# A change to a kernel

A Trainium2 kernel in raw Bass. Each change is traced through the code before it is run; then its result is given, and at the end why.

## The inputs

From the reference program:

~~~python
kernel_name = 'mk_adj_preln_d4_adj_r2_de0d44'
~~~

The reference program's inputs, by name, type and shape:

~~~text
x: float32 [2048, 256]
adj: float32 [2048, 2048]
L0_gnn_weight: float32 [256, 256]
L0_gnn_bias: float32 [256]
L2_gnn_W: float32 [256, 1024]
L2_gnn_a: float32 [4, 512, 1]
L3_gnn_weight: float32 [256, 256]
~~~

## The kernel

This version passes the check below. Parts that the changes do not touch are left out, as marked.

~~~python
from contextlib import ExitStack
import concourse.bass as bass
from concourse import mybir
F32 = mybir.dt.float32
F16 = mybir.dt.float16
ALU = mybir.AluOpType
ACT = mybir.ActivationFunctionType
AX_X = mybir.AxisListType.X
RMAX = bass.bass_isa.ReduceOp.max
P = 128
KB = 1024
ADJ_SCALE = 256.0
H_SCALE = 16.0
W_SCALE = 16.0
P_SCALE = 4096.0
LN_EPS = 1e-5
NORM_EPS = 1e-12
SLOPE = 0.01
def gnn_stack(nc, x_d, adj_d, w0_d, b0_d, w2_d, a2_d, w3_d, out_d):
    N, D = x_d.shape
    NB = N // P
    DC = D // P
    HEADS = a2_d.shape[0]
    HD = HEADS * D
    DE = D + 1
    DS = D + 2
    QB = 4
    NQ = NB // QB
    HALF = N // 2
    HBK = NB // 2
    TG = 4
    SLOTS = 7
    HALVES = 2 * NB
    XP = NB // 4
# ... lines 35 to 37 left out
    nat_dram = nc.dram_tensor("adj_parts", (NB * P, 2, N), F16, kind="Internal").ap()
    adjt_dram = nc.dram_tensor("adj_t", (NB, P, N), F32, kind="Internal").ap()
    u_dram = nc.dram_tensor("u_rows", (NB, HEADS, P), F32, kind="Internal").ap()
    with ExitStack() as ctx:
        def sb(name, shape, dt):
            return ctx.enter_context(nc.sbuf_tensor(name, shape, dt))
        def sem(name):
            return ctx.enter_context(nc.semaphore(name))
# ... lines 46 to 51 left out
        stats = sb("stats", [P, NB, 6], F32)
        mean_var = sb("mean_var", [P, NB, 2], F32)
        var_eps = sb("var_eps", [P, NB], F32)
        rstd = sb("rstd", [P, NB], F32)
# ... lines 56 to 75 left out
        ARENA = 184 * KB + 512
        arena = sb("arena", [P, ARENA // 4], F32)
        def view(off, shape, dt):
            size = 4 if dt == F32 else 2
            n = 1
            for s in shape:
                n *= s
            words = (n * size + 3) // 4
            v = arena[:, off // 4:off // 4 + words]
            if dt == F16:
                v = v.bitcast(F16)
            if len(shape) == 1:
                return v
            names = " ".join("abcd"[:len(shape)])
            return v.rearrange(f"p ({names}) -> p {names}", **{"abcd"[k]: s for k, s in enumerate(shape)})
        nat = view(0, [NB, 2, NB, P], F16)
        G0 = 128 * KB
        g_hi = view(G0, [NB, D], F16)
        g_lo = view(G0 + 8 * KB, [NB, D], F16)
        w0_f = view(G0, [DC, D], F32)
        w0_hi = view(G0 + 2 * KB, [DC, D], F16)
        w0_lo = view(G0 + 3 * KB, [DC, D], F16)
        w3_f = view(G0, [DC, D], F32)
        w3_s = view(G0 + 4 * KB, [DC, D], F16)
        h0_n = view(160 * KB, [2, D], F32)
        b0_bc = view(183 * KB, [D], F32)
        h0_t = view(G0 + 5 * KB, [3, 2 * DC, P], F16)
        H1 = 144 * KB
        hw = view(H1, [NB, D], F32)
        h1_hi = view(H1, [NB, DS], F16)
        h1_lo = view(H1 + NB * DS * 2, [NB, D], F16)
        STG = 162 * KB
        slots = [view(STG + 4 * KB * k, [HALF], F32) for k in range(5)] + [view(G0 + (12 - 4 * k) * KB, [HALF], F32) for k in range(2)]
        LN = 178 * KB
        ln_relu = view(LN, [2, D], F32)
        nat_max = view(LN + 2 * KB, [N], F16)
        HT = HEADS * NB * DS * 2
        H2T = 2 * HT + 48 * KB
# ... lines 114 to 129 left out
        PR = 2 * HT
# ... lines 131 to 133 left out
        U = PR + 16 * KB
# ... lines 135 to 148 left out
        turn_l2 = [view(RING3 + off, [2, QB, TG * P], F16) for off in (8 * KB, 16 * KB)]
        adjt_early = [view(RING3 + 8 * KB * (k + 1), [N], F32) for k in range(2)]
        COUNTS = (1, 2, 6, 7, 8, 11, 12)
        FILLS = (3, 4, 8, 9, 11, 13)
        HIGHS = (4, 6, 9, 10, 13)
        LOWS = (5, 7, 10, 12, 14)
        MAXIMA = 3
        AHEAD = 5
        DMA_ROWS = ()
        PE_ROWS = [t for t in range(AHEAD, NB) if t not in DMA_ROWS]
        WIDEN_AFTER = {0: (6,), 1: (7,), 3: (8,), 4: (9, 10), 5: (11,), 7: (12,), 8: (13, 14), 9: (15,)}
        SENT = ((0, 1), (1, 3), (3, 5), (5, 8), (8, 11), (11, NB))
        CHAIN0 = 2
        CHAIN1 = 3
        EARLY = 4
        E_EARLY = 8
        ACC = (3, 4, 5)
        ACC0 = (0, 2, 6, 7)
        HEAD_BANK = (4, 0)
        HT_RING = 7
        def adjt_slot(i):
            if i < 2:
                return adjt_early[i].rearrange("p (g m) -> p g m", g=QB)
            g = TG * ((i - 2) % 4)
            return e_in[:, :, g:g + TG, :].rearrange("p r j n -> p r (j n)")
        H0_BANK = (0, 1, 6)
        DINV_PIECES = ((0, 1), (1, 4), (4, 9), (9, NB))
        def inc_slot(t):
            return t % 2 if t < 4 else (t - 2) % 3
        def inc_use(t):
            return sum(inc_slot(k) == inc_slot(t) for k in range(t + 1))
        def inc_last(t):
            return max(k for k in range(t) if inc_slot(k) == inc_slot(t))
        def row_slot(t):
            return 2 + (4 * t) // 3
        ps = ctx.enter_context(nc.psum_tensor("ps", [P, 8, 512], F32))
        def ps16(bank):
            return ps[:, bank, :].bitcast(F16)
# ... lines 187 to 194 left out
        nat_sent = [sem(f"nat_sent{k}") for k in range(6)]
        bias_in = sem("bias_in")
        bias_added = sem("bias_added")
        nat_hi_done = sem("nat_hi_done")
        nat_lo_done = sem("nat_lo_done")
# ... lines 200 to 210 left out
        w0_lo_done = sem("w0_lo_done")
        normed = sem("normed")
        h0_hi_done = sem("h0_hi_done")
        h0_lo_done = sem("h0_lo_done")
# ... lines 215 to 224 left out
        dl = sem("dl")
        ve1 = sem("ve1")
        rs1 = sem("rs1")
        relu1 = sem("relu1")
        h1_hi_done = sem("h1_hi_done")
        h1_lo_done = sem("h1_lo_done")
# ... lines 231 to 302 left out
        def _(sp):
            def load_half(n):
                sp.dma_start(slots[n % SLOTS], adj_rows[n // 2][:, (n % 2) * HALF:(n % 2 + 1) * HALF]
                             ).then_inc(slot_in[n % SLOTS], 16)
            def load_x(p):
                sp.dma_start(x[:, XP * p:XP * p + XP, :], x_rows[:, XP * p:XP * p + XP, :]).then_inc(x_in[p], 16)
            for p in range(4):
                load_x(p)
            sp.dma_start(w0_f, w0_d.rearrange("(c p) d -> p c d", p=P)).then_inc(w0_in, 16)
            for n in range(SLOTS):
                load_half(n)
            for n in range(SLOTS, HALVES):
                sp.wait_ge(nat_lo_done, n - SLOTS + 1)
                load_half(n)
                if n == SLOTS + 4:
                    sp.wait_ge(w0_lo_done, 1)
                    sp.dma_start(w3_f, w3_d.rearrange("(c p) d -> p c d", p=P)).then_inc(w3_in, 16)
                    sp.dma_start(b0_bc, b0_d.partition_broadcast(P)).then_inc(bias_in, 16)
            def load_rows(t):
                sp.dma_start(rows[inc_slot(t)], adj_rows[t]).then_inc(rows_in[inc_slot(t)], 16)
            def reload_rows(t):
                sp.wait_ge(filled, inc_last(t) + 1)
                load_rows(t)
            def turn_inc(t):
                sp.wait_ge(inc_lo_done, t + 1)
                for part in range(2):
                    sp.dma_start_transpose(out=inc_parts[t % AHEAD][:, part, :, :], in_=inc_nat[t % 2][:, part, :]
                                           ).then_inc(inc_in[t % AHEAD], 16)
            def turn_adj(n, part):
                q, g = n // TG, n % TG
                if n >= 2 and part == 0:
                    sp.wait_ge(wide[(n - 2) % TG], 16 * ((n - 2) // TG + 1))
                slot = (turn_l1 if q == 0 else turn_l2)[n % 2]
                sp.dma_start_transpose(out=slot[:, part, :, :],
                                       in_=nat_dram[TG * P * g:TG * P * (g + 1), part, QB * P * q:QB * P * (q + 1)]
                                       ).then_inc(turned[n % 2], 16)
            sp.wait_ge(nat_lo_done, HALVES)
            for t in range(2):
                load_rows(t)
            reload_rows(2)
            reload_rows(3)
            sp.wait_ge(y_ps, 6)
            sp.wait_ge(max_made, 7)
            sp.wait_ge(nat_sent[3], 48)
            load_rows(4)
            sp.wait_ge(nat_sent[2], 32)
            turn_inc(0)
            sp.wait_ge(y_ps, 8)
            sp.wait_ge(max_made, 9)
            turn_inc(1)
            reload_rows(5)
            reload_rows(6)
            sp.wait_ge(y_ps, 10)
            sp.wait_ge(max_made, 11)
            sp.wait_ge(nat_sent[4], 48)
            sp.dma_start(w2_f, w2_d.rearrange("(c p) m -> p c m", p=P)).then_inc(w2_in, 16)
            sp.dma_start(a_bc, a2_d.rearrange("h e o -> (h e o)").partition_broadcast(P)
                         ).then_inc(w2_in, 16)
            sp.wait_ge(nat_sent[5], 80)
            for t in range(2, AHEAD):
                sp.wait_ge(y_ps, 10 + t)
                sp.wait_ge(max_made, 11 + t)
                turn_inc(t)
                if t == 2:
                    reload_rows(7)
            reload_rows(8)
            for k in range(5):
                sp.wait_ge(nat_sent[k], 16 * (SENT[k][1] - SENT[k][0]))
            sp.wait_ge(inc_in[4], 32)
            turn_adj(0, 0)
            reload_rows(9)
            turn_adj(0, 1)
            sp.wait_ge(inc_in[3], 32)
            turn_adj(1, 0)
            reload_rows(10)
            turn_adj(1, 1)
            reload_rows(11)
            reload_rows(12)
            turn_adj(2, 0)
            reload_rows(13)
            turn_adj(2, 1)
            reload_rows(14)
            turn_adj(3, 0)
            reload_rows(15)
            turn_adj(3, 1)
            def load_e(q):
                for g in range(NB // TG):
                    sp.wait_ge(wide[g], 16 * (q + 1))
                    if q > 0:
                        sp.wait_ge(p_done, (q - 1) * HEADS * NB + (HEADS - 1) * NB + TG * (g + 1))
                    for r in range(QB):
                        sp.dma_start(e_in[:, r, TG * g:TG * g + TG, :].rearrange("p j n -> p (j n)"),
                                     adjt_dram[QB * q + r][:, TG * g * P:(TG * g + TG) * P]
                                     ).then_inc(e_loaded[g], 16)
            sp.wait_ge(l1_ps, NB)
            load_e(0)
# ... lines 399 to 401 left out
            for h in range(HEADS):
                sp.dma_start(u_bc[:, h, :].rearrange("p (t n) -> p t n", t=NB),
                             u_dram[:, h, :].partition_broadcast(P)).then_inc(u_in[h], 16)
            sp.wait_ge(ht_ps, 2 * NB)
            for q in range(1, NQ):
# ... lines 407 to 412 left out
            def load_adjt(i):
                k = (i - 2) % 4
                sp.dma_start(adjt_slot(i), adjt_dram[i].rearrange("p (g m) -> p g m", g=QB)
                             ).then_inc(adjt_in[k], 16)
# ... lines 417 to 419 left out
            def store_out(t):
                sp.wait_ge(o_done, t + 1)
                sp.dma_start(out_rows[t], x[:, t, :]).then_inc(out_sent, 16)
# ... lines 423 to 429 left out
            sp.wait_ge(out_sent, 16 * NB)
        @block.gpsimd
        def _(pool):
            nc.gpsimd.memset(ident[:, :], 0.0).then_inc(ident_zero, 1)
            nc.gpsimd.memset(ones16[:, :], 1.0).then_inc(consts, 1)
            nc.gpsimd.memset(neg_half[:, :], -0.5).then_inc(consts, 1)
            pool.wait_ge(ident_zero, 1)
            nc.gpsimd.affine_select(out=ident[:, :], in_=ident[:, :], compare_op=ALU.not_equal, fill=1.0,
                                    base=0, pattern=[[-1, P]], channel_multiplier=1).then_inc(ident_zero, 1)
            pool.wait_ge(ident_zero, 2)
            nc.gpsimd.tensor_copy(ident16[:, :], ident[:, :]).then_inc(consts, 1)
            nc.gpsimd.memset(zero16[:, :], 0.0).then_inc(consts, 1)
            pool.wait_ge(consts, 4)
            for t in range(NB):
                if t % XP == 0:
                    p = t // XP
                    pool.wait_ge(stats_done, p + 1)
                    nc.gpsimd.tensor_tensor(rstd[:, XP * p:XP * p + XP], var_eps[:, XP * p:XP * p + XP],
                                            neg_half[:, XP * p:XP * p + XP], ALU.pow).then_inc(rstd_done, 1)
                    pool.wait_ge(rstd_done, p + 1)
                if t >= 2:
                    pool.wait_ge(h0_t_ps, t - 1)
                nc.gpsimd.tensor_scalar(h0_n[:, t % 2, :], x[:, t, :], mean_var[:, t, 0:1], rstd[:, t:t + 1],
                                        ALU.subtract, ALU.mult).then_inc(normed, 1)
            pool.wait_ge(bias_in, 16)
            for t in range(NB):
                pool.wait_ge(normed, t + 1)
                nc.gpsimd.tensor_tensor(x[:, t, :], x[:, t, :], b0_bc, ALU.add).then_inc(bias_added, 1)
            pool.wait_ge(deg_copied, 1)
            for lo, hi in DINV_PIECES:
                nc.gpsimd.tensor_tensor(dinv_in[:, lo:hi], deg[:, lo:hi], neg_half[:, lo:hi], ALU.pow
                                        ).then_inc(dinv_done, 1)
            def inverse_root1(t):
                pool.wait_ge(dl, CHAIN0 * (t + 1))
                if t >= 2:
                    pool.wait_ge(h1_lo_done, t - 1)
                nc.gpsimd.tensor_scalar(ln_relu[:, t % 2, :], x[:, t, :], mean_var[:, t % 2, 0:1], 0.0, ALU.subtract,
                                        ALU.max).then_inc(relu1, 1)
                pool.wait_ge(ve1, t + 1)
                nc.gpsimd.tensor_tensor(rstd[:, t:t + 1], var_eps[:, t:t + 1], neg_half[:, 0:1], ALU.pow
                                        ).then_inc(rs1, 1)
            def inverse_root2(t):
                pool.wait_ge(ve2, t + 1)
                nc.gpsimd.tensor_tensor(row_n[:, t % 2, 2:3], row_n[:, t % 2, 1:2], neg_half[:, 0:1], ALU.pow
                                        ).then_inc(rs2, 1)
            def inverse_count(t):
                pool.wait_ge(counted, t + 1)
                nc.gpsimd.tensor_scalar(cnt[:, t:t + 1], cnt[:, t:t + 1], NORM_EPS ** 2, None, ALU.max
                                        ).then_inc(floored, 1)
                pool.wait_ge(floored, t + 1)
                nc.gpsimd.tensor_tensor(c_row[:, t:t + 1], cnt[:, t:t + 1], neg_half[:, 0:1], ALU.pow
                                        ).then_inc(c_done, 1)
            def wide_rows(n):
                q, g = n // TG, n % TG
                return adjt_dram[QB * q:QB * (q + 1), :, TG * P * g:TG * P * (g + 1)].rearrange("r p m -> p r m")
            def turned_slot(n):
                return (turn_l1 if n < QB else turn_l2)[n % 2]
            def widen_high(n):
                pool.wait_ge(turned[n % 2], 32 * (n // 2 + 1))
                nc.gpsimd.dma_start(wide_rows(n), turned_slot(n)[:, 0, :, :]).then_inc(wide_hi, 16)
            def add_low(n):
                pool.wait_ge(wide_hi, 16 * (n + 1))
                nc.gpsimd.dma_start(wide_rows(n), turned_slot(n)[:, 1, :, :], accum_op=ALU.add
                                    ).then_inc(wide[n % TG], 16)
            for t in range(NB):
                inverse_root1(t)
                if t - 1 in COUNTS:
                    inverse_count(COUNTS.index(t - 1))
            for t in range(NB):
                if t >= 1:
                    inverse_root2(t - 1)
                if 2 <= t and t + 5 < NB:
                    inverse_count(t + 5)
                if t == 5:
                    widen_high(0)
                if t == 6:
                    add_low(0)
                    widen_high(1)
                if t == 7:
                    add_low(1)
                if t == 9:
                    widen_high(2)
                if t == 10:
                    add_low(2)
                    widen_high(3)
                if t == 11:
                    add_low(3)
            inverse_root2(NB - 1)
            pool.wait_ge(amax_part, 1)
            nc.gpsimd.partition_all_reduce(amax[:, 1:2], amax[:, 0:1], P, RMAX).then_inc(amax_all, 1)
            for n in range(QB, QB + 2):
                widen_high(n)
                add_low(n)
            for group in range(NQ * HEADS - 1):
                q = group // HEADS
                pool.wait_ge(head_scaled, (group + 1) * QB)
                nc.gpsimd.dma_start(x[:, QB * q:QB * (q + 1), :], head_out[:, :, :], accum_op=ALU.add
                                    ).then_inc(head_added, 16)
                for n in WIDEN_AFTER.get(group, ()):
# ... lines 529 to 531 left out
        def _(pe):
            mm = nc.tensor.matmul
            pe.wait_ge(consts, 4)
            def turn_w3():
                pe.wait_ge(w3_signed, 1)
                for c in range(DC):
                    for oc in range(DC):
                        ins = nc.tensor.transpose(ps16(5)[:, (c * DC + oc) * P:(c * DC + oc + 1) * P],
                                                  w3_s[:, oc, c * P:(c + 1) * P], ident16[:, :])
                ins.then_inc(w3_t_ps, 1)
            def degrees(n):
                j, s = n // 2, n % 2
                pe.wait_ge(nat_lo_done, n + 1)
                for a in range(s * HBK, (s + 1) * HBK):
                    for part in range(2):
                        ins = mm(ps[:, 4, a:a + 1], nat[:, a, part, j, :], ones16[:, 0:1], start=False,
                                 stop=(j == NB - 1 and part == 1), skip_group_check=True)
                return ins
            def h0_transposes(t):
                pe.wait_ge(normed, t + 1)
                if t >= 3:
                    pe.wait_ge(h0_lo_done, t - 2)
                for c in range(DC):
                    ins = nc.tensor.transpose(ps[:, H0_BANK[t % 3], c * P:(c + 1) * P],
                                              h0_n[:, t % 2, c * P:(c + 1) * P],
                                              ident[:, :])
                ins.then_inc(h0_t_ps, 1)
            def h0_products(t):
                b = t % 2
                pe.wait_ge(h0_lo_done, t + 1)
                if t == 0:
                    pe.wait_ge(w0_lo_done, 1)
# ... lines 564 to 575 left out
            def unread(count):
                for k in range(count):
                    mm(ps[:, 7, :].rearrange("p (a n) -> p a n", a=4), ones16[:, :], nat[:, 0:4, 0, 0, :],
                       start=True, stop=True)
# ... lines 580 to 592 left out
            def layer0(t):
                if t >= 4:
                    pe.wait_ge(y_taken, t - 3)
                bank = ACC0[t % 4]
                for j in range(NB):
                    mm(ps[:, bank, 0:D], nat[:, t, 0, j, :], g_hi[:, j, :], start=(j == 0), stop=False)
                    mm(ps[:, bank, 0:D], nat[:, t, 0, j, :], g_lo[:, j, :], start=False, stop=False)
                    ins = mm(ps[:, bank, 0:D], nat[:, t, 1, j, :], g_hi[:, j, :], start=False,
                             stop=(j == NB - 1))
                ins.then_inc(y_ps, 1)
# ... lines 603 to 626 left out
            def products1(t, g):
# ... lines 628 to 637 left out
                for a in range(TG):
                    j = TG * g + a
                    if t == 0:
                        pe.wait_ge(h1_lo_done, j + 1)
                    s, e = (j == 0), (j == NB - 1)
                    mm(ps[:, bank, 0:DE], parts[:, 0, j, :], h1_hi[:, j, 0:DE], start=s, stop=False)
# ... lines 644 to 647 left out
            def h2_transposes(t):
                b = t % 2
                pe.wait_ge(h2_hi_done, t + 1)
                pe.wait_ge(h2_lo_done, t + 1)
                if t >= 1:
                    pe.wait_ge(h2_t_done, t)
                for part, src in enumerate((h2_hi, h2_lo)):
                    for c in range(DC):
                        ins = nc.tensor.transpose(ps16(6)[:, (part * DC + c) * P:(part * DC + c + 1) * P],
                                                  src[:, b, c * P:(c + 1) * P], ident16[:, :])
                ins.then_inc(h2_t_ps, 1)
            def scores(t):
                pe.wait_ge(h2_t_done, t + 1)
                n = 0
                for ha, wb in ((0, wa_hi), (0, wa_lo), (1, wa_hi)):
                    for c in range(DC):
                        ins = mm(ps[:, 7, t * 2 * HEADS:(t + 1) * 2 * HEADS],
                                 h2_t[:, ha * DC + c, t * P:(t + 1) * P], wb[:, c, :], start=(n == 0),
                                 stop=(n == 5), skip_group_check=True)
                        n += 1
                ins.then_inc(sd_ps, 1)
# ... lines 669 to 684 left out
            def ht_block(t, halves=(0, 1)):
                for half in halves:
                    k = 2 * t + half
                    if k >= HT_RING:
                        pe.wait_ge(ht_lo_done, 2 * (k - HT_RING) + 2)
                    n = 0
                    for ha, wb in ((0, w2_hi), (0, w2_lo), (1, w2_hi)):
                        for c in range(DC):
                            ins = mm(ps[:, k % HT_RING, :], h2_t[:, ha * DC + c, t * P:(t + 1) * P],
                                     wb[:, c, 512 * half:512 * half + 512], start=(n == 0), stop=(n == 5))
                            n += 1
                    ins.then_inc(ht_ps, 1)
# ... lines 697 to 758 left out
            def binary_turn(q, pair, bank, ba):
                pe.wait_ge(ba_done, QB * q + 2 * pair + 2)
                for k in range(2 * DC):
                    ins = nc.tensor.transpose(ps16(bank)[:, k * P:(k + 1) * P],
                                              ba[:, 2 * pair + k // DC, (k % DC) * P:(k % DC + 1) * P],
                                              ident16[:, :])
                ins.then_inc(ba_t_ps, 1)
            def binary_product(q, pair, bank, bat):
                pe.wait_ge(ba_t_done, 2 * q + pair + 1)
                for k in range(2 * DC):
                    ins = mm(ps[:, bank, (k // DC) * D:(k // DC + 1) * D], bat[:, pair, k, :],
                             bw_t[:, k % DC, :], start=(k % DC == 0), stop=(k % DC == DC - 1))
                ins.then_inc(xw_ps, 1)
            def quarter(q, first):
                for head in range(HEADS):
                    head_products(q, head, first)
            for q in range(NQ):
                quarter(q, q == 0)
            def layer3_products(i, blocks):
                k, bank = (4 + i) % 8, 4 + i % 4
                for j in blocks:
                    mm(ps[:, bank, 0:D], at3[:, k, 0, j, :], xw[:, j, :], start=(j == 0), stop=False)
                    ins = mm(ps[:, bank, 0:D], at3[:, k, 1, j, :], xw[:, j, :], start=False, stop=(j == NB - 1))
                return ins
# ... lines 783 to 805 left out
        def _(act):
            copy = ACT.Copy
            def adj_high(n):
                j, s = n // 2, n % 2
                act.wait_ge(slot_in[n % SLOTS], 16 * (n // SLOTS + 1))
                nc.scalar.activation(nat[:, s * HBK:(s + 1) * HBK, 0, j, :],
                                     slots[n % SLOTS].rearrange("p (a n) -> p a n", a=HBK), copy,
                                     scale=ADJ_SCALE).then_inc(nat_hi_done, 1)
            def h0_high(t):
                act.wait_ge(h0_t_ps, t + 1)
                if t >= 3:
                    act.wait_ge(hw_ps, t - 2)
                nc.scalar.activation(h0_t[:, t % 3, 0:DC, :].rearrange("p a n -> p (a n)"),
                                     ps[:, H0_BANK[t % 3], 0:D], ACT.Relu).then_inc(h0_hi_done, 1)
            def hw_copy(t):
                act.wait_ge(hw_ps, t + 1)
                nc.scalar.activation(hw[:, t, :], ps[:, 2 + t % 2, 0:D], copy,
                                     scale=1.0 / (H_SCALE * W_SCALE)).then_inc(hw_done, 1)
# ... lines 824 to 837 left out
            def send_nat(k):
                lo, hi = SENT[k]
                for b in range(lo, hi):
                    nc.scalar.dma_start(nat_dram[b * P:(b + 1) * P], nat[:, b, :, :, :].rearrange("p a j n -> p a (j n)")
                                        ).then_inc(nat_sent[k], 16)
# ... lines 843 to 855 left out
            def h1_high(t):
                act.wait_ge(relu1, t + 1)
                act.wait_ge(rs1, t + 1)
                nc.scalar.activation(h1_hi[:, t, 0:D], ln_relu[:, t % 2, :], copy, scale=rstd[:, t:t + 1]
                                     ).then_inc(h1_hi_done, 1)
# ... lines 861 to 873 left out
            def h2_high(t):
                b = t % 2
                act.wait_ge(relu2, t + 1)
                act.wait_ge(rs2, t + 1)
                nc.scalar.activation(h2_hi[:, b, :], h2_relu[:, b, :], copy, scale=row_n[:, b, 2:3]
                                     ).then_inc(h2_hi_done, 1)
            def h2_turned(t):
                act.wait_ge(h2_t_ps, t + 1)
                nc.scalar.activation(h2_t[:, :, t * P:(t + 1) * P],
                                     ps16(6)[:, 0:2 * DC * P].rearrange("p (a n) -> p a n", a=2 * DC), copy
                                     ).then_inc(h2_t_done, 1)
            def part_high(t, g):
                n = 4 * PE_ROWS.index(t) + g
                act.wait_ge(t_ps, n + 1)
                if g == 0:
                    act.wait_ge(l1_ps, t - AHEAD + 1)
                nc.scalar.activation(inc_parts[t % AHEAD][:, 0, TG * g:TG * g + TG, :].rearrange("p j n -> p (j n)"),
                                     ps[:, n % 3, :], copy, scale=ADJ_SCALE).then_inc(part_hi_done, 1)
            def sign(t):
                act.wait_ge(rows_in[inc_slot(t)], 16 * inc_use(t))
                if t == 0:
                    act.wait_ge(y_ps, 1)
                    act.wait_ge(max_made, 2)
                    act.wait_ge(nat_sent[0], 16)
                if t >= 2:
                    act.wait_ge(filled, t - 1)
                nc.scalar.activation(mask[:, t % 2, :], rows[inc_slot(t)], ACT.Sign).then_inc(signed, 1)
            def count(t):
                act.wait_ge(signed, t + 1)
                nc.scalar.activation(mask[:, t % 2, :], mask[:, t % 2, :], ACT.Relu, accum_out=cnt[:, t:t + 1]
                                     ).then_inc(counted, 1)
# ... lines 905 to 934 left out
            def exp_adj(q, j):
                if j % TG == 0:
                    act.wait_ge(e_loaded[j // TG], 16 * QB * (q + 1))
                nc.scalar.activation(e_in[:, :, j, :], e_in[:, :, j, :], ACT.Exp, bias=amax[:, 2:3],
                                     scale=1.0 / ADJ_SCALE
                                     ).then_inc(e_exp, 1)
# ... lines 941 to 953 left out
            def ht_high(t):
                for h in range(HEADS):
                    act.wait_ge(ht_ps, 2 * t + h // 2 + 1)
                    nc.scalar.activation(ht_hi[:, h, t, 0:D],
                                         ps[:, (2 * t + h // 2) % HT_RING, (h % 2) * D:(h % 2 + 1) * D], copy,
                                         scale=vp_j[:, t, h:h + 1]).then_inc(ht_hi_done, 1)
# ... lines 960 to 966 left out
            def first_high(j):
                act.wait_ge(p_done, j + 1)
                nc.scalar.activation(p_hi[:, j, :], prob[:, j, :], copy).then_inc(p_hi_done, 1)
# ... lines 970 to 978 left out
            def scale_head(group, b, r):
                if r == 0:
                    act.wait_ge(inv_done, group + 1)
                    if group > 0:
                        act.wait_ge(head_added, 16 * group)
                nc.scalar.activation(head_out[:, r, :], ps[:, HEAD_BANK[b] + r, 0:D], copy,
                                     scale=inv_l[:, b, r:r + 1]).then_inc(head_scaled, 1)
            def hold(r, k):
                nc.scalar.activation(held_act[:, 2 * r + k:2 * r + k + 1], neg_half[:, 0:1], copy)
# ... lines 988 to 1006 left out
            def binary_turned(q, pair, bat, bank=0):
                act.wait_ge(ba_t_ps, 2 * q + pair + 1)
                nc.scalar.activation(bat[:, pair, :, :].rearrange("p k n -> p (k n)"),
                                     ps16(bank + pair)[:, 0:2 * DC * P], copy).then_inc(ba_t_done, 1)
            def binary_out(q, pair, bank=2):
                act.wait_ge(xw_ps, 2 * q + pair + 1)
                nc.scalar.activation(xw[:, QB * q + 2 * pair:QB * q + 2 * pair + 2, :].rearrange("p t d -> p (t d)"),
                                     ps[:, bank + pair, :], copy, scale=1.0 / ADJ_SCALE).then_inc(xw_done, 1)
# ... lines 1015 to 1089 left out
        def _(dve):
            v = nc.vector
            made = [0]
            def hold(k):
                v.memset(held[:, k:k + 1], 0.0)
            def link(ins):
                made[0] += 1
                ins.then_inc(dv, 1)
                dve.wait_ge(dv, made[0])
            def sign_w3():
                dve.wait_ge(w3_in, 16)
                link(v.tensor_scalar(w3_s, w3_f, 0.0, None, ALU.is_lt))
                v.scalar_tensor_tensor(w3_s, w3_f, 0.0, w3_s, ALU.is_gt, ALU.subtract).then_inc(w3_signed, 1)
            def x_stats(p):
                dve.wait_ge(x_in[p], 16)
                for t in range(XP * p, XP * p + XP):
                    ins = v.bn_stats(stats[:, t, :], x[:, t, :])
                link(ins)
                for t in range(XP * p, XP * p + XP):
                    ins = v.bn_aggr(mean_var[:, t, :], stats[:, t, :])
                link(ins)
                v.tensor_scalar(var_eps[:, XP * p:XP * p + XP], mean_var[:, XP * p:XP * p + XP, 1], LN_EPS,
                                H_SCALE ** -2, ALU.add, ALU.mult).then_inc(stats_done, 1)
            def adj_low(n):
                j, s = n // 2, n % 2
                dve.wait_ge(nat_hi_done, n + 1)
                v.scalar_tensor_tensor(nat[:, s * HBK:(s + 1) * HBK, 1, j, :],
                                       slots[n % SLOTS].rearrange("p (a n) -> p a n", a=HBK), ADJ_SCALE,
                                       nat[:, s * HBK:(s + 1) * HBK, 0, j, :], ALU.mult, ALU.subtract
                                       ).then_inc(nat_lo_done, 1)
            def h0_low(t):
                dve.wait_ge(h0_hi_done, t + 1)
                v.scalar_tensor_tensor(h0_t[:, t % 3, DC:2 * DC, :].rearrange("p a n -> p (a n)"),
                                       ps[:, H0_BANK[t % 3], 0:D], 0.0,
                                       h0_t[:, t % 3, 0:DC, :].rearrange("p a n -> p (a n)"), ALU.max, ALU.subtract
                                       ).then_inc(h0_lo_done, 1)
            for p in range(4):
                x_stats(p)
            for n in range(HALVES):
                adj_low(n)
                if n == 4:
                    dve.wait_ge(w0_hi_done, 1)
                    v.scalar_tensor_tensor(w0_lo, w0_f, W_SCALE, w0_hi, ALU.mult, ALU.subtract
                                           ).then_inc(w0_lo_done, 1)
                if n == SLOTS + 11:
# ... lines 1135 to 1138 left out
            dve.wait_ge(deg_done, 1)
            v.tensor_scalar(deg[:, :], ps[:, 4, 0:NB], 2.0 ** -16, None, ALU.mult).then_inc(deg_copied, 1)
            dve.wait_ge(hw_done, NB)
            for t in range(NB):
                dve.wait_ge(g_hi_done, t + 1)
                v.scalar_tensor_tensor(g_lo[:, t, :], hw[:, t, :], dinv_in[:, t:t + 1], g_hi[:, t, :],
                                       ALU.mult, ALU.subtract).then_inc(g_lo_done, 1)
            dve.wait_ge(dinv_done, len(DINV_PIECES))
            v.tensor_scalar(dinv_out[:, :], dinv_in[:, :], 2.0 ** -16, None, ALU.mult).then_inc(dinv_scaled, 1)
            dve.wait_ge(dinv_scaled, 1)
            dve.wait_ge(g_lo_done, NB)
            v.memset(h1_hi[:, :, D:DE], H_SCALE).then_inc(ones_col, 1)
            dve.wait_ge(bias_added, NB)
            v.memset(nat_max, 0.0).then_inc(max_made, 1)
            def h1_low(t, b):
                dve.wait_ge(h1_hi_done, t + 1)
                v.scalar_tensor_tensor(h1_lo[:, t, :], ln_relu[:, b, :], rstd[:, bass.ds(t, 1)],
                                       h1_hi[:, t, 0:D], ALU.mult, ALU.subtract).then_inc(h1_lo_done, 1)
            def maxima(t):
                dve.wait_ge(max_made, t + 1)
                v.tensor_tensor(nat_max, nat_max, nat[:, t, 0, :, :].rearrange("p a n -> p (a n)"), ALU.max
                                ).then_inc(max_made, 1)
            def layer0(t):
                b = t % 2
                dve.wait_ge(y_ps, t + 1)
                v.scalar_tensor_tensor(x[:, t, :], ps[:, ACC0[t % 4], 0:D], dinv_out[:, t:t + 1], x[:, t, :],
                                       ALU.mult, ALU.add).then_inc(y_taken, 1)
                if t >= 1:
                    h1_low(t - 1, 1 - b)
                dve.wait_ge(y_taken, t + 1)
                hold(0 + 2 * b)
                v.bn_stats(stats[:, b, :], x[:, t, :]).then_inc(dl, 1)
                dve.wait_ge(dl, CHAIN0 * t + 1)
                hold(1 + 2 * b)
                v.bn_aggr(mean_var[:, b, :], stats[:, b, :]).then_inc(dl, 1)
                dve.wait_ge(dl, CHAIN0 * t + 2)
                v.tensor_scalar(var_eps[:, t:t + 1], mean_var[:, b, 1:2], LN_EPS, H_SCALE ** -2,
                                ALU.add, ALU.mult).then_inc(ve1, 1)
            def w2_a(c, heads):
                for h in heads:
                    for side in range(2):
                        k = side * HEADS + h
                        v.tensor_tensor_reduce(wa_junk[2 * h + side], w2_f[:, c, h * D:(h + 1) * D],
                                               a_bc[:, (2 * h + side) * D:(2 * h + side + 1) * D],
                                               W_SCALE, 0.0, ALU.mult, ALU.add, wa[:, c, k:k + 1]
                                               ).then_inc(wa_part, 1)
            def w2_a_parts():
                dve.wait_ge(wa_part, 4 * HEADS)
                link(v.tensor_copy(wa_hi[:, :, :], wa[:, :, :]))
                v.tensor_tensor(wa_lo[:, :, :], wa[:, :, :], wa_hi[:, :, :], ALU.subtract).then_inc(wa_done, 1)
            def fill(t):
                dve.wait_ge(c_done, t + 1)
                if t < 2:
                    dve.wait_ge(nat_sent[1], 32)
                if t - 2 in PE_ROWS:
                    dve.wait_ge(t_ps, 4 * PE_ROWS.index(t - 2) + 4)
                v.scalar_tensor_tensor(inc[:, t % 2, :], mask[:, t % 2, :], c_row[:, t:t + 1], rows[inc_slot(t)],
                                       ALU.mult, ALU.add).then_inc(filled, 1)
            def part_low(t, g):
                n = 4 * PE_ROWS.index(t) + g
                dve.wait_ge(part_hi_done, n + 1)
                v.scalar_tensor_tensor(inc_parts[t % AHEAD][:, 1, TG * g:TG * g + TG, :].rearrange("p j n -> p (j n)"),
                                       ps[:, n % 3, :], ADJ_SCALE,
                                       inc_parts[t % AHEAD][:, 0, TG * g:TG * g + TG, :].rearrange("p j n -> p (j n)"),
                                       ALU.mult, ALU.subtract).then_inc(part_lo_done, 1)
            def inc_low(t):
                dve.wait_ge(inc_hi_done, t + 1)
                v.scalar_tensor_tensor(inc_nat[t % 2][:, 1, :], inc[:, t % 2, :], ADJ_SCALE, inc_nat[t % 2][:, 0, :],
                                       ALU.mult, ALU.subtract).then_inc(inc_lo_done, 1)
            for t in range(MAXIMA):
                maxima(t)
            for t in range(NB):
                if t + MAXIMA < NB:
                    maxima(t + MAXIMA)
                layer0(t)
                if t in FILLS:
                    fill(FILLS.index(t))
                if t in LOWS:
                    inc_low(LOWS.index(t))
            h1_low(NB - 1, 1)
            def after(t, k, ins):
                ins.then_inc(dm, 1)
                dve.wait_ge(dm, CHAIN1 * t + k)
            def row_sums(t):
                rn = row_n[:, t % 2, :]
                bank = ACC[t % 3]
                dve.wait_ge(l1_ps, t + 1)
                after(t, 1, v.reciprocal(rn[:, 0:1], ps[:, bank, D:DE]))
                v.scalar_tensor_tensor(x[:, t, :], ps[:, bank, 0:D], rn[:, 0:1], x[:, t, :],
                                       ALU.mult, ALU.add).then_inc(l1_taken, 1)
            def row_norm(t):
                b = t % 2
                rn = row_n[:, b, :]
                dve.wait_ge(l1_taken, t + 1)
                hold(0 + 2 * b)
                after(t, 2, v.bn_stats(stats[:, b, :], x[:, t, :]))
                hold(1 + 2 * b)
                after(t, 3, v.bn_aggr(mean_var[:, b, :], stats[:, b, :]))
                v.tensor_scalar(rn[:, 1:2], mean_var[:, b, 1:2], LN_EPS, H_SCALE ** -2, ALU.add, ALU.mult
                                ).then_inc(ve2, 1)
                v.tensor_scalar(h2_relu[:, b, :], x[:, t, :], mean_var[:, b, 0:1], 0.0, ALU.subtract, ALU.max
                                ).then_inc(relu2, 1)
            def h2_low(t):
                b = t % 2
                dve.wait_ge(h2_hi_done, t + 1)
                if t >= 2:
                    dve.wait_ge(h2_t_ps, t - 1)
                v.scalar_tensor_tensor(h2_lo[:, b, :], h2_relu[:, b, :], row_n[:, b, 2:3], h2_hi[:, b, :],
                                       ALU.mult, ALU.subtract).then_inc(h2_lo_done, 1)
            for t in range(NB):
                more = t + 3 in PE_ROWS
# ... lines 1250 to 1279 left out
                if t == 11:
                    dve.wait_ge(max_made, NB + 1)
                    v.tensor_reduce(amax[:, 0:1], nat_max, AX_X, ALU.max).then_inc(amax_part, 1)
            row_sums(NB - 1)
            row_norm(NB - 1)
# ... lines 1285 to 1294 left out
            dmax_bc = ps[:, 7:8, 384:384 + HEADS].broadcast_to([P, NB, HEADS])
            v.tensor_tensor(w_j[:, :, :], sd[:, :, HEADS:2 * HEADS], dmax_bc, ALU.subtract).then_inc(d_shift, 1)
            link(v.tensor_tensor(up_i[:, :, :], sd[:, :, 0:HEADS], dmax_bc, ALU.add))
            v.tensor_scalar(up_i[:, :, :], up_i[:, :, :], 0.0, None, ALU.max).then_inc(up_arg, 1)
            dve.wait_ge(exps, 3)
            v.tensor_scalar(up_i[:, :, :], up_i[:, :, :], P_SCALE, None, ALU.mult).then_inc(scaled_u, 1)
# ... lines 1301 to 1305 left out
            v.scalar_tensor_tensor(ht_lo[:, :, :, D], vp_cols, H_SCALE * W_SCALE, ht_hi[:, :, :, D],
                                   ALU.mult, ALU.subtract).then_inc(ht_ones, 1)
            def numerators(q, h, j, step):
                if h == 0:
                    dve.wait_ge(e_exp, NB * q + j + 1)
                v.scalar_tensor_tensor(prob[:, j % 4, :].rearrange("p (r n) -> p r n", r=QB),
                                       u_bc[:, h, q * (QB * P):(q + 1) * (QB * P)
                                            ].rearrange("p (r n) -> p r n", r=QB),
                                       w_j[:, j, h:h + 1], e_in[:, :, j, :], ALU.max, ALU.mult).then_inc(p_done, 1)
            def low_part(j, step):
                dve.wait_ge(p_hi_done, step + 1)
                v.tensor_tensor(p_lo[:, j % 4, :], prob[:, j % 4, :], p_hi[:, j % 4, :], ALU.subtract
                                ).then_inc(p_lo_done, 1)
            def ht_low(t):
                for h in range(HEADS):
                    if h % 2 == 0:
                        dve.wait_ge(ht_hi_done, HEADS * t + h + 2)
                    v.scalar_tensor_tensor(ht_lo[:, h, t, 0:D],
                                           ps[:, (2 * t + h // 2) % HT_RING, (h % 2) * D:(h % 2 + 1) * D],
                                           vp_j[:, t, h:h + 1], ht_hi[:, h, t, 0:D],
                                           ALU.mult, ALU.subtract).then_inc(ht_lo_done, 1)
            for t in range(NB):
                ht_low(t)
# ... lines 1329 to 1344 left out
            def head_inverse(group, b):
                dve.wait_ge(p_used, (group + 1) * NB)
                v.tensor_scalar(inv_l[:, b, :], ps[:, HEAD_BANK[b]:HEAD_BANK[b] + QB, D], float(HEADS), None, ALU.mult
                                ).then_inc(sum4, 1)
                dve.wait_ge(sum4, group + 1)
                v.reciprocal(inv_l[:, b, :], inv_l[:, b, :]).then_inc(inv_done, 1)
            def at3_low(i, part, parts=4):
                k = (4 + i) % 8
                if part == 0:
                    dve.wait_ge(at3_hi_done, i + 1)
                high = at3[:, k, 0, :, :].rearrange("p (g j) n -> p g (j n)", g=QB)
                low = at3[:, k, 1, :, :].rearrange("p (g j) n -> p g (j n)", g=QB)
                source = adjt_slot(i)
                if parts > 1:
                    high, low, source = high[:, part, :], low[:, part, :], source[:, part, :]
                ins = v.tensor_tensor(low, source, high, ALU.subtract)
                if part == parts - 1:
                    ins.then_inc(at3_lo_done, 1)
# ... lines 1363 to 1383 left out
            for r in range(QB):
                t = NB - QB + r
                v.scalar_tensor_tensor(x[:, t, :], ps[:, HEAD_BANK[1] + r, 0:D], inv_l[:, 1, r:r + 1], x[:, t, :],
                                       ALU.mult, ALU.add).then_inc(head_scaled, 1)
            def layer3_out(t):
                dve.wait_ge(o_ps, t + 1)
                v.scalar_tensor_tensor(x[:, t, :], ps[:, 4 + t % 4, 0:D], 0.0, x[:, t, :], ALU.max, ALU.add
                                       ).then_inc(o_done, 1)
# ... lines 1392 to 1398 left out
_INS = ["x", "adj", "L0_gnn_weight", "L0_gnn_bias", "L2_gnn_W", "L2_gnn_a", "L3_gnn_weight"]
_OUT = ((2048, 256), "float32")
def kernel(**inputs):
# ... lines 1402 to 1407 left out
    for name in _INS:
        a = _np.ascontiguousarray(inputs[name])
        arrays[f"in_{name}_dram"] = a
        args.append(nc.dram_tensor(f"in_{name}_dram", a.shape, _mybir.dt.from_np(a.dtype),
                                   kind="ExternalInput").ap())
    args.append(nc.dram_tensor("out_dram", _OUT[0], _mybir.dt.from_np(_np.dtype(_OUT[1])),
# ... lines 1414 to 1418 left out
~~~

## The check

Each version is built for the chip and then run in the instruction-level simulator with its race detector on. The run must end, and the outputs must be finite and agree with the reference within bounds. A version can fail by a data race, a semaphore race, a deadlock, NaN or inf, wrong values, a read of memory that it has not written, or a refusal by the build. The simulator fills memory that was never written with NaN and refuses most reads of bytes that still belong to an earlier tile.

## Change 1, to the kernel above

~~~diff
--- before.py
+++ after.py
@@ -98,7 +98,7 @@
         w3_f = view(G0, [DC, D], F32)
         w3_s = view(G0 + 4 * KB, [DC, D], F16)
         h0_n = view(160 * KB, [2, D], F32)
-        b0_bc = view(183 * KB, [D], F32)
+        b0_bc = view(160 * KB, [D], F32)
         h0_t = view(G0 + 5 * KB, [3, 2 * DC, P], F16)
         H1 = 144 * KB
         hw = view(H1, [NB, D], F32)
@@ -158,8 +158,6 @@
         PE_ROWS = [t for t in range(AHEAD, NB) if t not in DMA_ROWS]
         WIDEN_AFTER = {0: (6,), 1: (7,), 3: (8,), 4: (9, 10), 5: (11,), 7: (12,), 8: (13, 14), 9: (15,)}
         SENT = ((0, 1), (1, 3), (3, 5), (5, 8), (8, 11), (11, NB))
-        CHAIN0 = 2
-        CHAIN1 = 3
         EARLY = 4
         E_EARLY = 8
         ACC = (3, 4, 5)
@@ -317,7 +315,6 @@
                 if n == SLOTS + 4:
                     sp.wait_ge(w0_lo_done, 1)
                     sp.dma_start(w3_f, w3_d.rearrange("(c p) d -> p c d", p=P)).then_inc(w3_in, 16)
-                    sp.dma_start(b0_bc, b0_d.partition_broadcast(P)).then_inc(bias_in, 16)
             def load_rows(t):
                 sp.dma_start(rows[inc_slot(t)], adj_rows[t]).then_inc(rows_in[inc_slot(t)], 16)
             def reload_rows(t):
@@ -336,6 +333,8 @@
                 sp.dma_start_transpose(out=slot[:, part, :, :],
                                        in_=nat_dram[TG * P * g:TG * P * (g + 1), part, QB * P * q:QB * P * (q + 1)]
                                        ).then_inc(turned[n % 2], 16)
+            sp.wait_ge(h0_lo_done, NB)
+            sp.dma_start(b0_bc, b0_d.partition_broadcast(P)).then_inc(bias_in, 16)
             sp.wait_ge(nat_lo_done, HALVES)
             for t in range(2):
                 load_rows(t)
@@ -365,25 +364,23 @@
                 turn_inc(t)
                 if t == 2:
                     reload_rows(7)
-            reload_rows(8)
+            for t in range(8, 12):
+                reload_rows(t)
             for k in range(5):
                 sp.wait_ge(nat_sent[k], 16 * (SENT[k][1] - SENT[k][0]))
             sp.wait_ge(inc_in[4], 32)
             turn_adj(0, 0)
-            reload_rows(9)
             turn_adj(0, 1)
+            reload_rows(12)
             sp.wait_ge(inc_in[3], 32)
             turn_adj(1, 0)
-            reload_rows(10)
+            reload_rows(13)
             turn_adj(1, 1)
-            reload_rows(11)
-            reload_rows(12)
+            reload_rows(14)
             turn_adj(2, 0)
-            reload_rows(13)
+            reload_rows(15)
             turn_adj(2, 1)
-            reload_rows(14)
             turn_adj(3, 0)
-            reload_rows(15)
             turn_adj(3, 1)
             def load_e(q):
                 for g in range(NB // TG):
@@ -451,20 +448,14 @@
                     pool.wait_ge(h0_t_ps, t - 1)
                 nc.gpsimd.tensor_scalar(h0_n[:, t % 2, :], x[:, t, :], mean_var[:, t, 0:1], rstd[:, t:t + 1],
                                         ALU.subtract, ALU.mult).then_inc(normed, 1)
-            pool.wait_ge(bias_in, 16)
-            for t in range(NB):
-                pool.wait_ge(normed, t + 1)
-                nc.gpsimd.tensor_tensor(x[:, t, :], x[:, t, :], b0_bc, ALU.add).then_inc(bias_added, 1)
             pool.wait_ge(deg_copied, 1)
             for lo, hi in DINV_PIECES:
                 nc.gpsimd.tensor_tensor(dinv_in[:, lo:hi], deg[:, lo:hi], neg_half[:, lo:hi], ALU.pow
                                         ).then_inc(dinv_done, 1)
+            pool.wait_ge(bias_in, 16)
+            for t in range(NB):
+                nc.gpsimd.tensor_tensor(x[:, t, :], x[:, t, :], b0_bc, ALU.add).then_inc(bias_added, 1)
             def inverse_root1(t):
-                pool.wait_ge(dl, CHAIN0 * (t + 1))
-                if t >= 2:
-                    pool.wait_ge(h1_lo_done, t - 1)
-                nc.gpsimd.tensor_scalar(ln_relu[:, t % 2, :], x[:, t, :], mean_var[:, t % 2, 0:1], 0.0, ALU.subtract,
-                                        ALU.max).then_inc(relu1, 1)
                 pool.wait_ge(ve1, t + 1)
                 nc.gpsimd.tensor_tensor(rstd[:, t:t + 1], var_eps[:, t:t + 1], neg_half[:, 0:1], ALU.pow
                                         ).then_inc(rs1, 1)
@@ -500,19 +491,20 @@
                     inverse_root2(t - 1)
                 if 2 <= t and t + 5 < NB:
                     inverse_count(t + 5)
-                if t == 5:
+                if t == 6:
                     widen_high(0)
-                if t == 6:
+                if t == 7:
                     add_low(0)
+                if t == 8:
                     widen_high(1)
-                if t == 7:
+                if t == 9:
                     add_low(1)
-                if t == 9:
+                if t == 11:
                     widen_high(2)
-                if t == 10:
+                if t == 12:
                     add_low(2)
                     widen_high(3)
-                if t == 11:
+                if t == 13:
                     add_low(3)
             inverse_root2(NB - 1)
             pool.wait_ge(amax_part, 1)
@@ -1148,8 +1140,8 @@
             dve.wait_ge(dinv_scaled, 1)
             dve.wait_ge(g_lo_done, NB)
             v.memset(h1_hi[:, :, D:DE], H_SCALE).then_inc(ones_col, 1)
-            dve.wait_ge(bias_added, NB)
             v.memset(nat_max, 0.0).then_inc(max_made, 1)
+            CHAIN0 = 2
             def h1_low(t, b):
                 dve.wait_ge(h1_hi_done, t + 1)
                 v.scalar_tensor_tensor(h1_lo[:, t, :], ln_relu[:, b, :], rstd[:, bass.ds(t, 1)],
@@ -1160,6 +1152,7 @@
                                 ).then_inc(max_made, 1)
             def layer0(t):
                 b = t % 2
+                dve.wait_ge(bias_added, t + 1)
                 dve.wait_ge(y_ps, t + 1)
                 v.scalar_tensor_tensor(x[:, t, :], ps[:, ACC0[t % 4], 0:D], dinv_out[:, t:t + 1], x[:, t, :],
                                        ALU.mult, ALU.add).then_inc(y_taken, 1)
@@ -1174,6 +1167,8 @@
                 dve.wait_ge(dl, CHAIN0 * t + 2)
                 v.tensor_scalar(var_eps[:, t:t + 1], mean_var[:, b, 1:2], LN_EPS, H_SCALE ** -2,
                                 ALU.add, ALU.mult).then_inc(ve1, 1)
+                v.tensor_scalar(ln_relu[:, b, :], x[:, t, :], mean_var[:, b, 0:1], 0.0, ALU.subtract,
+                                ALU.max).then_inc(relu1, 1)
             def w2_a(c, heads):
                 for h in heads:
                     for side in range(2):
@@ -1216,6 +1211,7 @@
                 if t in LOWS:
                     inc_low(LOWS.index(t))
             h1_low(NB - 1, 1)
+            CHAIN1 = 3
             def after(t, k, ins):
                 ins.then_inc(dm, 1)
                 dve.wait_ge(dm, CHAIN1 * t + k)
~~~

### Trace

1. Hunks in order.
- `b0_bc` moves from 183 KB to 160 KB.
- `CHAIN0` and `CHAIN1` leave the outer scope and reappear in the vector block.
- The bias DMA moves behind `sp.wait_ge(h0_lo_done, NB)`.
- `reload_rows(9..15)` move earlier among the `turn_adj` calls.
- Pool's bias adds move behind the `dinv_in` powers and lose their `normed` waits. Pool's `ln_relu` instruction and its waits on `dl` and `h1_lo_done` go.
- The first four `widen_high`/`add_low` pairs move to later trips.
- The vector engine drops `bias_added, NB` before `memset(nat_max)`, waits `bias_added, t + 1` in `layer0`, and writes `ln_relu` there.

2. Bytes of the new `b0_bc`: [256] F32 is 1024 bytes, 163840 to 164864.
- `h0_n` is [2, 256] F32 from 163840, so its slot 0 is covered exactly.
- `hw` ends at 147456 + 16384 = 163840, so it does not touch.
- `h1_hi` is 16·258·2 = 8256 bytes, so `h1_lo` runs from 155712 to 163904. The last 64 bytes, the tail of row 15, lie on `b0_bc`.
- The slots start at 162 KB, or sit inside 136–144 KB. Placement of `rows` and the later rings is left out and is not guessed at.

3. Can the bias DMA overwrite a live `h0_n`? `h0_lo_done` at 16 needs `h0_hi_done` 16, hence `h0_t_ps` 16, so every PE read of `h0_n` has completed, and `normed` 16 before that. The wait closes it.

4. Can `h1_lo` row 15 overwrite a bias still being read? `h1_low(15)` comes after `layer0(15)`, which waited `bias_added, 16`, the last Pool read of `b0_bc`. Rows 0 to 14 end by 155712 + 15·512 = 163392, below the bias. No conflict.

5. Does SP's new wait stall the h0 chain? All `load_half` calls, `w0_f` and `w3_f` are already issued. The chain is Pool normalise, PE transpose, ACT high, DVE low, and its printed waits name no later SP load. Part of `h0_products` and the calls to `h0_low` are left out. `deg_copied` follows, and no printed wait there needs the bias.

6. Pool's in-place adds without `normed`: the read of `x[:, t, :]` and the write are both Pool's. The Trainium skill's GPSIMD page says consecutive Pool instructions do not form a barrier between cores. But `bias_in` 16 follows `h0_lo_done` 16 and so all `normed`. The first vector reads of `x` precede `stats_done`, which Pool waited on.

7. Vector reads of the biased `x`: `layer0(0)` waits `bias_added` 1, trip 7 waits 8, trip 15 waits 16. Each reads only row t while Pool may add to later rows. `bn_aggr` rewrites `mean_var[:, 0:2]`, formerly read by the normalisation; all normalisations precede the first bias add, by step 6. `var_eps` rewriting is ordered likewise.

8. Does `memset(nat_max)` lose a needed order? `nat_max` spans 180–184 KB and the old bias at 183 KB lay in it; that is gone. Staging slot 4 spans 178–182 KB. ACT reads it in `adj_high` and the vector engine in `adj_low`, which waits `nat_hi_done` for all 32 halves earlier on this queue. The vector engine's own reads in `adj_low` are covered by `dve.wait_ge(g_lo_done, NB)` before the memset, so nothing printed remains to be ordered.

9. `ln_relu` on the vector engine: is its input fresh? `x[:, t]` was waited through `y_taken, t + 1`, and `mean_var[:, b]` through `dl, 2t + 2`, just before `var_eps`. The vector page says the DRAIN after each op does not make a same-engine read-after-write safe, but these semaphores do. The operands are an SBUF tensor, a [P,1] F32 pointer and an immediate, a form legal on this engine.

10. Slot reuse of `ln_relu`, trip 2: ACT's `h1_high(0)` must have read slot 0. `layer0(2)` runs `h1_low(1)`, waiting `h1_hi_done` 2, which covers `h1_high(0)`. The vector engine's own read `h1_low(0)` was in trip 1, with `dl` completions of later instructions since. At trip 15 the count is 15, which covers the reader of row 13. `h1_low(15)` waits `h1_hi_done` 16, hence `relu1` 16, so its read is ordered too. ACT overwriting `hw` by `h1_hi` follows `relu1`, issued after the vector wait for `g_lo_done, NB`.

11. Cycle in layer 0? `h1_low(t-1)` needs `rs1` t, from Pool after `ve1` t; `ve1` is issued in `layer0(t-1)` before the wait. `relu1` comes from the same trip. Pool reaches `inverse_root1(0)` after sixteen adds that wait for nothing from the vector loop. The chain always advances.

12. Row reloads. `inc_slot` for 8..15 is 0,1,2,0,1,2,0,1, so row t waits `filled` t−2, that is `fill(t-3)`. Rows 8 to 15 are issued earlier or equally early relative to the turns, and `filled` still guards each slot.

13. Could Pool block on a turn that itself needs Pool? `widen_high(0)` at t=6 needs `turn_adj(0,1)`, behind reload 11, so `fill(8)`. Its `c_done` 9 comes from Pool at t=3. Pool has by then issued `inverse_root2(0..5)`. The vector loop is partly left out; `more = t + 3 in PE_ROWS` suggests row 8 is consumed around trip 5, so its fill would come by then, within the released `rs2` 6.

14. Next pair: `widen_high(1)` at t=8 needs reload 13, so `fill(10)`, by the same reading about trip 7, while `rs2` 8 is out; `c_done` 11 was issued at t=5. `widen_high(2)` at t=11 needs reload 15, so `fill(12)`, about trip 9; its count was at t=7. `turn_adj(2,0)` waits `wide[0]` 16 from `add_low(0)` at t=7, and rows up to 14 are loaded before that wait. `turn_adj(3,0)` waits `wide[1]` 16 from t=9, ahead of `widen_high(3)` at t=12. No cycle appears.

15. Turn slots: `inc_in[4]` and `inc_in[3]` still precede turns 0 and 1, and all transposes are on one SP queue. Reuse at n≥2 is held by `wide`.

16. Names: `CHAIN0` and `CHAIN1` are bound before `layer0` and `after` are called; Pool's printed use is deleted.

17. Weighing: the riskiest access is the bias DMA onto `h0_n`, closed by `sp.wait_ge(h0_lo_done, NB)`; its other neighbour is closed by `dve.wait_ge(bias_added, t + 1)`. The remaining doubt is the unprinted fill schedule behind the later widening. The forecast is that the check is passed.

Verdict before the run: it passes the check (chance of passing: 87 in 100).

### Result

The version passed the check. It also gave the right result on a Trainium2 chip.

## Why change 1 passed

A near version deadlocked:

~~~text
DeadlockException: Deadlock detected!
simulate(): machine quiescent with 52 timeline(s) still parked — deadlock:
  core 0 I-10180: parked on SemWait { wait: SyncWait { sync_type: semaphore, id: 126, ant_name: Some("bias_added"), wait_mode: sem_ge_imm, wait_value: Some(1), wait_reg: None }, receive_overhead_ns: 11 }
  core 0 I-120: parked on SemWait { wait: SyncWait { sync_type: semaphore, id: 170, ant_name: Some("filled"), wait_mode: sem_ge_imm, wait_value: Some(1), wait_reg: None }, receive_overhead_ns: 0 }
[cut]
~~~

From that version to this one:

~~~diff
--- before.py
+++ after.py
@@ -334,4 +334,6 @@
                                        in_=nat_dram[TG * P * g:TG * P * (g + 1), part, QB * P * q:QB * P * (q + 1)]
                                        ).then_inc(turned[n % 2], 16)
+            sp.wait_ge(h0_lo_done, NB)
+            sp.dma_start(b0_bc, b0_d.partition_broadcast(P)).then_inc(bias_in, 16)
             sp.wait_ge(nat_lo_done, HALVES)
             for t in range(2):
~~~

The rule comes from the code: a wait needs its increments issued, and a reused buffer needs its last reader done. The change takes the bias load out of the `n == SLOTS + 4` branch and puts it on the bytes of `h0_n` slot 0 (160 KB). `sp.wait_ge(h0_lo_done, NB)` orders it: 16 low parts imply 16 PE transposes, so no read of `h0_n` remains. The printed h0 waits need no later SP load.

The DMA behind that wait is the only printed increment of `bias_in`. Pool's `pool.wait_ge(bias_in, 16)` then passes, the adds raise `bias_added`, and `layer0(t)` waits `t + 1` before taking row t.

The near version lacks both lines, so Pool never begins the adds. Its message shows I-10180 parked on `bias_added` at 1, likely `layer0(0)`, and I-120 on `filled` at 1, likely SP's `reload_rows(2)`: `inc_last(2)` is 0, and the first fill comes after `layer0(3)`. That run shows the loss of both lines; the DMA without its wait was not run. Of `h1_lo`, the bias overlaps only the last 64 bytes of row 15, which is written after `bias_added` 16.

The trace in hindsight. The forecast was right. Steps 3, 5 and 11 decided it: the wait covers `h0_n`, the wait itself is reachable, and the adds need nothing from the vector loop. The near run blocks at exactly that producer. The byte sums (155712, 163392, 163904) and the `filled` and `c_done` counts recount correctly. Steps 13 and 14 guessed the fill schedule from `more = t + 3 in PE_ROWS`, with the rest left out; step 5 also leaned on partly unprinted `h0_products`. The pass settles that no deadlock arises from the later widening or the earlier reloads in this run.

To carry over. When a load moves to a reused buffer, check that its DMA is still issued, that it waits for the old buffer's last reader, and that this wait needs nothing behind the load.
